# Two-layer graph network kernel: scratch placement of the tile-number iota, and Pool and PE ordering at the hand-over to the attention edge loop

A Trainium2 kernel in raw Bass, reviewed for correctness before it was run.

## The reference

~~~python
import numpy as np
import jax
import jax.numpy as jnp
def _softmax(x, axis=-1):
    return jax.nn.softmax(x, axis=axis)
def _gelu(x):
    return jax.nn.gelu(x, approximate=True)
def _silu(x):
    return jax.nn.silu(x)
def _sigmoid(x):
    return jax.nn.sigmoid(x)
def _layernorm(x, axis=-1, eps=1e-05):
    m = jnp.mean(x, axis=axis, keepdims=True)
    v = jnp.var(x, axis=axis, keepdims=True)
    return (x - m) / jnp.sqrt(v + eps)
def _scatter_add(tgt, idx, src, axis=0):
    return tgt.at[idx].add(src)
def _segment_sum(src, seg, n):
    return jax.ops.segment_sum(src, seg, n)
kernel_name = 'mk_gnn_resnorm_d2_gnn_r8_7e9587'
def setup_inputs(seed: int=0):
    np.random.seed(seed)
    _w = jnp.asarray
    def _rec_inputs():
        import jax
        import jax.numpy as jnp
        _gk = jax.random.key(seed)
        x = -0.0001006 + 1 * jax.random.normal(jax.random.fold_in(_gk, 1), (12500, 96), jnp.float32)
        _s = jax.random.randint(jax.random.fold_in(_gk, 2), (100000,), 0, 12500, jnp.int32)
        _d = jax.random.randint(jax.random.fold_in(_gk, 3), (100000,), 0, 12500, jnp.int32)
        _loop = jnp.arange(12500, dtype=jnp.int32)
        src = jnp.concatenate([_s, _d, _loop])
        dst = jnp.concatenate([_d, _s, _loop])
        _o = jnp.argsort(dst, stable=True)
        src = src[_o]
        dst = dst[_o]
        edge_attr_96 = 5.93493e-05 + 1.00006 * jax.random.normal(jax.random.fold_in(_gk, 12), (212500, 96), jnp.float32)
        return (x, src, dst, edge_attr_96)
    x, src, dst, edge_attr_96 = _rec_inputs()
    def _L0_gnn_setup():
        import jax, jax.numpy as jnp
        import numpy as np
        EPS = 1e-07
        BETA = 1.0
        key = jax.random.key(seed)
        k1, k2, k3, k4 = jax.random.split(key, 4)
        N, E, D_IN, D_OUT = (6250, 100000, 96, 96)
        feat = jax.random.normal(k1, (N, D_IN), dtype=jnp.float32)
        src = jax.random.randint(k2, (E,), 0, N, dtype=jnp.int32)
        dst = jax.random.randint(k3, (E,), 0, N, dtype=jnp.int32)
        W = jax.random.normal(k4, (D_IN, D_OUT), dtype=jnp.float32) / np.sqrt(D_IN)
        b = jnp.zeros((D_OUT,), dtype=jnp.float32)
        return {'feat': feat, 'src': src, 'dst': dst, 'W': W, 'b': b}
    _L0_gnn_all = _L0_gnn_setup()
    _L0_gnn_in = {k: v for k, v in _L0_gnn_all.items() if k in ('W', 'b')}
    del _L0_gnn_all
    def _L1_gnn_setup():
        import jax, jax.numpy as jnp
        import numpy as np
        N_NODES = 6250
        N_EDGES = 100000
        IN_DIM = 96
        NUM_HEADS = 8
        HEAD_DIM = IN_DIM // NUM_HEADS
        key = jax.random.key(seed)
        ks = jax.random.split(key, 11)
        s = 1.0 / np.sqrt(IN_DIM)
        return {'x': jax.random.normal(ks[0], (N_NODES, IN_DIM), dtype=jnp.float32), 'edge_index': jax.random.randint(ks[1], (2, N_EDGES), 0, N_NODES, dtype=jnp.int64), 'edge_attr': jax.random.normal(ks[2], (N_EDGES, IN_DIM), dtype=jnp.float32), 'Wq': jax.random.normal(ks[3], (IN_DIM, IN_DIM), dtype=jnp.float32) * s, 'bq': jax.random.normal(ks[4], (IN_DIM,), dtype=jnp.float32) * s, 'Wk': jax.random.normal(ks[5], (IN_DIM, IN_DIM), dtype=jnp.float32) * s, 'bk': jax.random.normal(ks[6], (IN_DIM,), dtype=jnp.float32) * s, 'We': jax.random.normal(ks[7], (IN_DIM, IN_DIM), dtype=jnp.float32) * s, 'be': jax.random.normal(ks[8], (IN_DIM,), dtype=jnp.float32) * s, 'Wv': jax.random.normal(ks[9], (IN_DIM, IN_DIM), dtype=jnp.float32) * s, 'bv': jax.random.normal(ks[10], (IN_DIM,), dtype=jnp.float32) * s}
    _L1_gnn_all = _L1_gnn_setup()
    _L1_gnn_in = {k: v for k, v in _L1_gnn_all.items() if k in ('Wq', 'bq', 'Wk', 'bk', 'We', 'be', 'Wv', 'bv')}
    del _L1_gnn_all
    return {'x': x, 'src': src, 'dst': dst, 'edge_attr_96': edge_attr_96, 'L0_gnn_W': _L0_gnn_in['W'], 'L0_gnn_b': _L0_gnn_in['b'], 'L1_gnn_Wq': _L1_gnn_in['Wq'], 'L1_gnn_bq': _L1_gnn_in['bq'], 'L1_gnn_Wk': _L1_gnn_in['Wk'], 'L1_gnn_bk': _L1_gnn_in['bk'], 'L1_gnn_We': _L1_gnn_in['We'], 'L1_gnn_be': _L1_gnn_in['be'], 'L1_gnn_Wv': _L1_gnn_in['Wv'], 'L1_gnn_bv': _L1_gnn_in['bv']}
def reference(x, src, dst, edge_attr_96, L0_gnn_W, L0_gnn_b, L1_gnn_Wq, L1_gnn_bq, L1_gnn_Wk, L1_gnn_bk, L1_gnn_We, L1_gnn_be, L1_gnn_Wv, L1_gnn_bv):
    import jax
    import jax.numpy as jnp
    def _L0_gnn_ref(feat, src, dst, W, b):
        import jax, jax.numpy as jnp
        import numpy as np
        EPS = 1e-07
        BETA = 1.0
        N = feat.shape[0]
        m = jax.nn.relu(feat[src]) + EPS
        logits = BETA * m
        seg_max = jax.ops.segment_max(logits, dst, num_segments=N)
        ex = jnp.exp(logits - seg_max[dst])
        denom = jax.ops.segment_sum(ex, dst, num_segments=N)
        a = ex / denom[dst]
        msg = jax.ops.segment_sum(a * m, dst, num_segments=N)
        feats = feat + msg
        return feats @ W + b
    def _L1_gnn_ref(x, edge_index, edge_attr, Wq, bq, Wk, bk, We, be, Wv, bv):
        import jax, jax.numpy as jnp
        import numpy as np
        N_NODES = 6250
        N_EDGES = 100000
        IN_DIM = 96
        NUM_HEADS = 8
        HEAD_DIM = IN_DIM // NUM_HEADS
        N = x.shape[0]
        H, D = (NUM_HEADS, HEAD_DIM)
        Q_h = (x @ Wq + bq).reshape(N, H, D)
        K_h = (x @ Wk + bk).reshape(N, H, D)
        V_h = (x @ Wv + bv).reshape(N, H, D)
        E = (edge_attr @ We + be).reshape(-1, H, D)
        src_idx = edge_index[0]
        dst_idx = edge_index[1]
        src = K_h[src_idx]
        dest = Q_h[dst_idx]
        score = src * dest / jnp.sqrt(jnp.asarray(D, x.dtype))
        score = score * E
        score = jnp.exp(jnp.clip(score.sum(-1, keepdims=True), -5.0, 5.0))
        msg = V_h[src_idx] * score
        wV = jax.ops.segment_sum(msg, dst_idx, num_segments=N)
        Z = jax.ops.segment_sum(score, dst_idx, num_segments=N)
        h_out = wV / (Z + 1e-06)
        return h_out.reshape(N, H * D)
    edge_index = jnp.stack([src, dst])
    x = _layernorm(x + _L0_gnn_ref(x, src, dst, L0_gnn_W, L0_gnn_b), axis=-1)
    x = _layernorm(x + _L1_gnn_ref(x, edge_index, edge_attr_96, L1_gnn_Wq, L1_gnn_bq, L1_gnn_Wk, L1_gnn_bk, L1_gnn_We, L1_gnn_be, L1_gnn_Wv, L1_gnn_bv), axis=-1)
    return x
_drawn_inputs = setup_inputs
def setup_inputs(seed=0):
    import zlib
    import numpy as np
    out = dict(_drawn_inputs(seed))
    spreads = {'L0_gnn_b': (0.0, 0.1)}
    factors = {}
    for name, (base, spread) in spreads.items():
        noise = np.random.default_rng([zlib.crc32(name.encode()), seed]).standard_normal(out[name].shape)
        drawn = base * np.exp(spread * noise) if base else spread * noise
        out[name] = jnp.asarray(drawn.astype(out[name].dtype))
    for name, factor in factors.items():
        out[name] = (out[name] * factor).astype(out[name].dtype)
    return out
~~~

## The kernel before

This version failed with a data race:

~~~text
RaceCondition: Single-core race (core 0)
WRITE(sums) without proper synchronization with prior op READ(sums) which is DVE instruction #2, but this WRITE is only synchronized with DVE instructions through #0.
Prior Instruction I-1642 : DVE TensorCopy wait:S[s_dve]>=1 out=[dt.float32@onehot_set:[[2048, 128], [1, 1661]]] in=[dt.int32@sums_set+14480:[[18816, 128], [1, 1661]]]  update:S[s_dve]++1
Current Instruction I-452 :  PL TensorScalarPtr wait:S[s_xin5]>=16 out=[dt.float32@sums_set+13536:[[18816, 128], [192, 14], [1, 96]]] in=[dt.float32@xs_set+6720:[[9408, 128], [1, 1344]], 0, 0.0000001] op0=AluOpType.max reverse0=False op1=AluOpType.add reverse1=False apply_transpose=False is_tensor_scalar_addr=False is_scalar_tensor_tensor=False is_tensor_tensor_scan=False negate_second_output=False  update:S[s_m]++1
~~~

~~~python
from contextlib import ExitStack
import concourse.bass as bass
from concourse import mybir
from concourse.alu_op_type import AluOpType as ALU
FP32 = mybir.dt.float32
I32 = mybir.dt.int32
U16 = mybir.dt.uint16
BF16 = mybir.dt.bfloat16
ACT = mybir.ActivationFunctionType
AX = mybir.AxisListType
DVE_ENGINE = mybir.EngineType.DVE
PE_ENGINE = mybir.EngineType.PE
SP_ENGINE = mybir.EngineType.SP
P = 128
NODES, EDGES, D, HEADS = 12500, 212500, 96, 8
HD = D // HEADS
NT = -(-NODES // P)
ET = -(-EDGES // P)
LAST_ROWS = NODES - (NT - 1) * P
G = 4
RING = 4
BODY = G * RING
TURNS = -(-(ET + NT - 1) // BODY)
SCOLS = -(-((TURNS + 1) * BODY) // P)
STEPS = SCOLS * P
W0 = 2 * D
W1 = D + HEADS
C = 7
CHUNKS = NT // C
BLOCKS = 7
BT = NT // BLOCKS
TINY = 1e-37
EPS_MSG, EPS_LN, EPS_Z, CLIP = 1e-7, 1e-5, 1e-6, 5.0
def build(nc, x, ids, dst_last, edge_t, w0, wqkv, we, out):
    ctx = ExitStack()
    with ctx:
        def sb(name, shape, dt=FP32):
            return ctx.enter_context(nc.sbuf_tensor(name, shape, dt))
        def ps(name, shape, dt=FP32):
            return ctx.enter_context(nc.psum_tensor(name, shape, dt))
        def sem(name):
            return ctx.enter_context(nc.semaphore(name))
        table0 = nc.dram_tensor("table0", (NT * P, W0), FP32, kind="Internal").ap()
        table1 = nc.dram_tensor("table1", (NT * P, 2 * D), FP32, kind="Internal").ap()
        steps_dram = nc.dram_tensor("steps_dram", (4, STEPS), I32, kind="Internal").ap()
        xs = sb("xs", [P, NT, D])
        sums = sb("sums", [P, NT * W0])
        qs = sb("qs", [P, NT * D])
        rows = sb("rows", [P, RING, G, W0])
        onehot = sb("onehot", [P, RING, G, P])
        score = sb("score", [P, G, HEADS])
        idx = sb("idx", [P, RING, G], I32)
        src_t = sb("src_t", [P, STEPS], U16)
        rel_t = sb("rel_t", [P, STEPS], BF16)
        step_tab = sb("step_tab", [4, STEPS], I32)
        iota_n = sb("iota_n", [P, P])
        ident = sb("ident", [P, P])
        w0_sb = sb("w0_sb", [D + 1, D])
        wqkv_sb = sb("wqkv_sb", [D + 1, 3 * D])
        we_sb = sb("we_sb", [D + 1, D])
        xt = sb("xt", [D + 1, 2, C * P])
        ys = sb("ys", [P, 2, C, D])
        bn = sb("bn", [P, C, 6])
        mv = sb("mv", [P, C, 2])
        std = sb("std", [P, C])
        scale = sb("scale", [P, 2, C, 2])
        zr = sb("zr", [P, 2, C, HEADS])
        xmax = sb("xmax", [P, BLOCKS])
        gmax = sb("gmax", [P, 3])
        used = [0]
        def carve(home, shape, dt=FP32, parts=P):
            n = 1
            for c in shape:
                n *= c
            t = home[0:parts, used[0]:used[0] + n]
            used[0] += n
            if dt != FP32:
                t = t.bitcast(dt)
            if len(shape) == 2:
                t = t.rearrange("p (a b) -> p a b", b=shape[1])
            if len(shape) == 3:
                t = t.rearrange("p (a b c) -> p a b c", b=shape[1], c=shape[2])
            return t
        ids_g = carve(qs, [SCOLS, 2 * P], I32)
        rel_s = carve(qs, [SCOLS, P])
        src_s = carve(qs, [SCOLS, P])
        hit = carve(qs, [ET])
        small = carve(qs, [5, SCOLS])
        pack = carve(qs, [4, SCOLS])
        pack_i = carve(qs, [P], I32, 4 * SCOLS)
        step_i = carve(qs, [SCOLS], I32)
        iota_p = carve(qs, [P], I32)
        iota_s = carve(qs, [SCOLS], I32)
        assert used[0] <= NT * D
        last_i = rows[:, :, :, :].rearrange("p a b c -> p (a b c)")[:, 0:ET].bitcast(I32)
        end_step = onehot[:, :, :, :].rearrange("p a b c -> p (a b c)")[:, 0:ET]
        used[0] = NT * W1
        ea = carve(sums, [RING, G, P], parts=D + 1)
        onehot_t = carve(sums, [2, G, P])
        vals = carve(sums, [2, G, W1])
        prod = carve(sums, [G, D])
        iota_e = carve(sums, [ET], I32)
        assert used[0] <= NT * W0
        sums0 = sums[:, :].rearrange("p (k c) -> p k c", c=W0)
        sums1 = sums[:, 0:NT * W1].rearrange("p (k c) -> p k c", c=W1)
        kv_ring = rows[:, :, :, :].rearrange("p a b c -> p (a b c)")[:, 0:2 * C * 2 * D].rearrange(
            "p (a k c) -> p a k c", a=2, c=2 * D)
        feat = onehot[:, :, :, :].rearrange("p a b c -> p (a b c)")[:, 0:2 * C * D].rearrange(
            "p (a k c) -> p a k c", a=2, c=D)
        banks = ps("banks", [P, 8, 512])
        flat = banks[:, :, :].rearrange("p a b -> p (a b)")
        ps_sum0 = [banks[:, 2 * b:2 * b + 2, :].rearrange("p a (c d) -> p a c d", d=256) for b in range(2)]
        ps_tr = flat[0:D, 0:C * P]
        ps_qn = banks[:, 0:2, :]
        ps_h = banks[:, 2:4, :]
        ps_kv = banks[:, 4:8, :]
        ps_e = [banks[:, b, 0:G * D] for b in range(2)]
        ps_q = [banks[:, 2 + b, 0:G * D] for b in range(2)]
        ps_t = banks[:, 4, :].rearrange("p (a b) -> p a b", b=P)
        ps_sum1 = [banks[:, 5 + b, 0:G * W1].rearrange("p (a b) -> p a b", b=W1) for b in range(2)]
        ps_misc = banks[:, 7, :]
        s_last = sem("s_last")
        s_x = [sem(f"s_xin{b}") for b in range(BLOCKS)]
        s_w = sem("s_w")
        s_iota = sem("s_iota")
        s_dve = sem("s_dve")
        s_step = sem("s_step")
        s_ids = sem("s_ids")
        s_tin = sem("s_tin")
        s_tps = sem("s_tps")
        s_tcp = sem("s_tcp")
        s_pack = sem("s_pack")
        s_tab = sem("s_tab")
        s_gm = sem("s_gm")
        s_gall = sem("s_gall")
        s_gneg = sem("s_gneg")
        s_m = sem("s_m")
        s_exp0 = sem("s_exp0")
        s_t0 = sem("s_t0")
        s_t0w = [sem(f"s_t0w{b}") for b in range(BLOCKS)]
        s_slot = sem("s_slot")
        s_rows = [sem(f"s_rows{r}") for r in range(RING)]
        s_hot = sem("s_hot")
        s_sum = sem("s_sum")
        s_add = sem("s_add")
        s_fch = sem("s_fch")
        s_feat = sem("s_feat")
        s_ftr = sem("s_ftr")
        s_ft = sem("s_ft")
        s_h = sem("s_h")
        s_y = sem("s_y")
        s_bn = sem("s_bn")
        s_ag = sem("s_ag")
        s_var = sem("s_var")
        s_std = sem("s_std")
        s_rec = sem("s_rec")
        s_scale = sem("s_scale")
        s_x1 = sem("s_x1")
        s_xcp = sem("s_xcp")
        s_ytr = sem("s_ytr")
        s_yt = sem("s_yt")
        s_qkv = sem("s_qkv")
        s_qcp = sem("s_qcp")
        s_kvcp = sem("s_kvcp")
        s_kvw = [sem(f"s_kvw{r}") for r in range(2)]
        s_zero = sem("s_zero")
        s_ones = sem("s_ones")
        s_slot1 = sem("s_slot1")
        s_rows1 = [sem(f"s_rows1_{r}") for r in range(RING)]
        s_ea = [sem(f"s_ea{r}") for r in range(RING)]
        s_hot1 = sem("s_hot1")
        s_tr = sem("s_tr")
        s_trc = sem("s_trc")
        s_eu = sem("s_eu")
        s_qe = sem("s_qe")
        s_mid = sem("s_mid")
        s_clip = sem("s_clip")
        s_exp1 = sem("s_exp1")
        s_vals = sem("s_vals")
        s_sum1 = sem("s_sum1")
        s_add1 = sem("s_add1")
        s_zch = sem("s_zch")
        s_out1 = sem("s_out1")
        s_y1 = sem("s_y1")
        s_bn1 = sem("s_bn1")
        s_ag1 = sem("s_ag1")
        s_var1 = sem("s_var1")
        s_std1 = sem("s_std1")
        s_rec1 = sem("s_rec1")
        s_scale1 = sem("s_scale1")
        s_y2 = sem("s_y2")
        s_out = [sem(f"s_stored{b}") for b in range(2)]
        nodes = "(k p) c -> p k c"
        why = "the step table is clamped to the tiles when it is made"
        def step_values(engine, row, at, top):
            return nc.values_load_multi_w_load_instructions(
                step_tab[row:row + 1, bass.ds(at, G)], engines=[engine], min_val=0, max_val=top,
                skip_runtime_bounds_check_because=why)[1]
        def chunk_loop(engine, part):
            part(0, 0, 0, True, 0)
            part(1, 1, 0, True, 1)
            with engine.Fori(0, (CHUNKS - 2) // 2) as i:
                for b in range(2):
                    part(i * 2 + (2 + b), b, i + 1, True, 2)
            part(CHUNKS, 0, CHUNKS // 2, False, 2)
            part(CHUNKS + 1, 1, CHUNKS // 2, False, 3)
        block = ctx.enter_context(nc.Block())
        @block.sync
        def _(sp):
            sp.dma_start(last_i, dst_last.to_broadcast([P, ET])).then_inc(s_last, 16)
            for b in range(BLOCKS):
                sp.dma_start(xs[:, b * BT:(b + 1) * BT, :],
                             x[b * BT * P:(b + 1) * BT * P].rearrange(nodes, p=P)).then_inc(s_x[b], 16)
            sp.dma_start(w0_sb[:, :], w0).then_inc(s_w, 16)
            sp.dma_start(wqkv_sb[:, :], wqkv).then_inc(s_w, 16)
            sp.dma_start(we_sb[:, :], we).then_inc(s_w, 16)
            for b in range(BLOCKS):
                sp.wait_ge(s_t0, b + 1)
                sp.dma_start(table0[b * BT * P:(b + 1) * BT * P].rearrange(nodes, p=P),
                             sums0[:, b * BT:(b + 1) * BT]).then_inc(s_t0w[b], 16)
            sp.wait_ge(s_pack, 1)
            sp.dma_start(steps_dram.rearrange("q (j s) -> (q j) s", s=P), pack_i).then_inc(s_tab, 16)
            sp.wait_ge(s_tab, 16)
            sp.dma_start(step_tab[:, :], steps_dram).then_inc(s_tab, 16)
            with sp.Fori(0, CHUNKS // 2) as i:
                for b in range(2):
                    sp.wait_ge(s_kvcp, i * 2 + (b + 1))
                    sp.dma_start(table1[bass.ds(i * (2 * C * P) + b * C * P, C * P)].rearrange(nodes, p=P),
                                 kv_ring[:, b]).then_inc(s_kvw[b], 16)
            def load_edges(at, r):
                for u, tile in enumerate(step_values(SP_ENGINE, 3, at, ET - 1)):
                    sp.dma_start(ea[0:D, r, u, :],
                                 edge_t[bass.ds(tile, 1)].rearrange("a c e -> (a c) e")).then_inc(s_ea[r], 16)
            sp.wait_ge(s_ones, 1)
            for r in range(RING):
                load_edges(r * G, r)
            with sp.Fori(0, TURNS) as i:
                for r in range(RING):
                    sp.wait_ge(s_eu, i * RING + (r + 1))
                    load_edges(i * BODY + (BODY + r * G), r)
            for r in range(RING):
                sp.wait_ge(s_ea[r], 16 * G * (TURNS + 1))
            with sp.Fori(0, CHUNKS // 2 - 1) as i:
                for b in range(2):
                    sp.wait_ge(s_y2, i * 2 + (b + 1))
                    sp.dma_start(out[bass.ds(i * (2 * C * P) + b * C * P, C * P)].rearrange(nodes, p=P),
                                 ys[:, b]).then_inc(s_out[b], 16)
            at = (CHUNKS - 2) * C * P
            sp.wait_ge(s_y2, CHUNKS - 1)
            sp.dma_start(out[at:at + C * P].rearrange(nodes, p=P), ys[:, 0]).then_inc(s_out[0], 16)
            sp.wait_ge(s_y2, CHUNKS)
            sp.dma_start(out[at + C * P:(NT - 1) * P].rearrange(nodes, p=P), ys[:, 1, 0:C - 1]).then_inc(s_out[1], 16)
            sp.dma_start(out[(NT - 1) * P:NODES], ys[0:LAST_ROWS, 1, C - 1]).then_inc(s_out[1], 16)
            sp.wait_ge(s_out[0], 16 * CHUNKS // 2)
            sp.wait_ge(s_out[1], 16 * (CHUNKS // 2 + 1))
        @block.gpsimd
        def _(pool):
            pool.iota(iota_e, pattern=[[1, ET]], base=0, channel_multiplier=0).then_inc(s_iota, 1)
            pool.iota(iota_p, pattern=[[1, P]], base=0, channel_multiplier=0).then_inc(s_iota, 1)
            pool.iota(iota_s, pattern=[[P, SCOLS]], base=0, channel_multiplier=1).then_inc(s_iota, 1)
            pool.wait_ge(s_iota, 3)
            pool.memset(xt[D:D + 1, :, :], 1.0).then_inc(s_iota, 1)
            pool.wait_ge(s_iota, 4)
            pool.memset(ident[:, :], 1.0).then_inc(s_iota, 1)
            pool.wait_ge(s_iota, 5)
            pool.affine_select(out=ident[:, :], in_=ident[:, :], compare_op=ALU.is_equal, fill=0.0,
                               base=0, pattern=[[-1, P]], channel_multiplier=1).then_inc(s_iota, 1)
            def messages(b):
                pool.wait_ge(s_x[b], 16)
                pool.tensor_scalar(sums0[:, b * BT:(b + 1) * BT, D:W0], xs[:, b * BT:(b + 1) * BT], 0.0, EPS_MSG,
                                   ALU.max, ALU.add).then_inc(s_m, 1)
            for b in range(BLOCKS):
                messages(b)
            pool.wait_ge(s_gm, 1)
            pool.partition_all_reduce(gmax[:, 1:2], gmax[:, 0:1], P, bass.bass_isa.ReduceOp.max).then_inc(s_gall, 1)
            pool.wait_ge(s_step, 1)
            for j in range(SCOLS):
                pool.indirect_dma_start(out=ids_g[:, j, :], out_offset=None, in_=ids,
                                        in_offset=bass.IndirectOffsetOnAxis(ap=step_i[:, j:j + 1], axis=0)
                                        ).then_inc(s_ids, 16)
            for b in range(BLOCKS):
                pool.wait_ge(s_t0w[b], 16)
            with pool.Fori(0, TURNS) as i:
                for r in range(RING):
                    pool.wait_ge(s_slot, i * RING + (r + 1))
                    pool.nop(nofuse=True)
                    for u in range(G):
                        pool.indirect_dma_start(out=rows[:, r, u, :], out_offset=None, in_=table0,
                                                in_offset=bass.IndirectOffsetOnAxis(ap=idx[:, r, u:u + 1], axis=0)
                                                ).then_inc(s_rows[r], 16)
            def keep(c, b):
                pool.wait_ge(s_x1, c + 1)
                pool.nop(nofuse=True)
                pool.tensor_copy(xs[:, bass.ds(c * C, C), :], ys[:, b]).then_inc(s_xcp, 1)
            with pool.Fori(0, CHUNKS // 2 - 1) as i:
                for b in range(2):
                    keep(i * 2 + b, b)
            pool.wait_ge(s_feat, CHUNKS)
            pool.memset(sums[:, 0:NT * W1], 0.0).then_inc(s_zero, 1)
            pool.memset(ea[D:D + 1, :, :, :], 1.0).then_inc(s_ones, 1)
            for b in range(2):
                pool.wait_ge(s_x1, CHUNKS - 1 + b)
                pool.tensor_copy(xs[:, (CHUNKS - 2 + b) * C:(CHUNKS - 1 + b) * C, :], ys[:, b]).then_inc(s_xcp, 1)
            for b in range(2):
                pool.wait_ge(s_kvw[b], 16 * (CHUNKS // 2))
            with pool.Fori(0, TURNS) as i:
                for r in range(RING):
                    pool.wait_ge(s_slot1, i * RING + (r + 1))
                    pool.nop(nofuse=True)
                    for u in range(G):
                        pool.indirect_dma_start(out=rows[:, r, u, :], out_offset=None, in_=table1,
                                                in_offset=bass.IndirectOffsetOnAxis(ap=idx[:, r, u:u + 1], axis=0)
                                                ).then_inc(s_rows1[r], 16)
            with pool.Fori(0, CHUNKS // 2) as i:
                for b in range(2):
                    pool.wait_ge(s_out1, i * 2 + (b + 1))
                    pool.nop(nofuse=True)
                    pool.tensor_tensor(ys[:, b], ys[:, b], xs[:, bass.ds(i * (2 * C) + b * C, C), :],
                                       ALU.add).then_inc(s_y1, 1)
        @block.tensor
        def _(pe):
            pe.wait_ge(s_iota, 6)
            for c in range(2 * SCOLS // 4 + 1):
                if c < 2 * SCOLS // 4:
                    pe.wait_ge(s_tin, 1 + (4 * c >= SCOLS))
                    if c:
                        pe.wait_ge(s_tcp, c)
                    for u in range(4):
                        n = 4 * c + u
                        m = rel_s[:, n, :] if n < SCOLS else src_s[:, n - SCOLS, :]
                        last = nc.tensor.transpose(ps_misc[:, u * P:(u + 1) * P], m, ident[:, :])
                    last.then_inc(s_tps, 1)
                else:
                    pe.wait_ge(s_tcp, c)
                    nc.tensor.transpose(ps_misc[0:4 * SCOLS, 0:P], pack[:, :, :].rearrange("p q j -> p (q j)"),
                                        ident[:, :]).then_inc(s_tps, 1)
            with pe.Fori(0, TURNS) as i:
                for r in range(RING):
                    pe.wait_ge(s_hot, i * RING + (r + 1))
                    pe.wait_ge(s_rows[r], i * (16 * G) + 16 * G)
                    for u in range(G):
                        last = nc.tensor.matmul(ps_sum0[r % 2][:, u // 2, u % 2, 0:W0], onehot[:, r, u, :],
                                                rows[:, r, u, :], start=True, stop=True)
                    last.then_inc(s_sum, 1)
            def products(c, b, half, enters, behind):
                if enters:
                    pe.wait_ge(s_feat, c + 1)
                    if behind >= 2:
                        pe.wait_ge(s_qcp, c - 1)
                    for u in range(C):
                        last = nc.tensor.transpose(ps_tr[:, u * P:(u + 1) * P], feat[:, b, u, :], ident[:, :])
                    last.then_inc(s_ftr, 1)
                    pe.wait_ge(s_ft, c + 1)
                    if behind >= 1:
                        pe.wait_ge(s_y, c)
                    for u in range(C):
                        last = nc.tensor.matmul(ps_h[:, u // 4, (u % 4) * D:(u % 4 + 1) * D],
                                                xt[:, 0, u * P:(u + 1) * P], w0_sb[:, :], start=True, stop=True)
                    last.then_inc(s_h, 1)
                if behind in (1, 2):
                    pe.wait_ge(s_x1, c)
                    if not enters:
                        pe.wait_ge(s_qcp, c - 1)
                    for u in range(C):
                        last = nc.tensor.transpose(ps_tr[:, u * P:(u + 1) * P], ys[:, 1 - b, u, :], ident[:, :])
                    last.then_inc(s_ytr, 1)
                    pe.wait_ge(s_yt, c)
                    if behind >= 2:
                        pe.wait_ge(s_kvcp, c - 1)
                    for u in range(C):
                        node = xt[:, 1, u * P:(u + 1) * P]
                        nc.tensor.matmul(ps_qn[:, u // 4, (u % 4) * D:(u % 4 + 1) * D], node, wqkv_sb[:, 0:D],
                                         start=True, stop=True)
                        last = nc.tensor.matmul(ps_kv[:, u // 2, (u % 2) * 2 * D:(u % 2 + 1) * 2 * D], node,
                                                wqkv_sb[:, D:3 * D], start=True, stop=True)
                    last.then_inc(s_qkv, 1)
            pe.wait_ge(s_w, 48)
            chunk_loop(pe, products)
            def scores_ahead(at, r, n, turn):
                pe.wait_ge(s_hot1, n)
                for u in range(G):
                    last = nc.tensor.transpose(ps_t[:, u, :], onehot[:, r, u, :], ident[:, :])
                last.then_inc(s_tr, 1)
                pe.wait_ge(s_ea[r], turn)
                for u in range(G):
                    last = nc.tensor.matmul(ps_e[r % 2][:, u * D:(u + 1) * D], ea[:, r, u, :], we_sb[:, :],
                                            start=True, stop=True)
                last.then_inc(s_eu, 1)
                offs = step_values(PE_ENGINE, 2, at, (NT - 1) * D)
                pe.wait_ge(s_trc, n)
                for u in range(G):
                    last = nc.tensor.matmul(ps_q[r % 2][:, u * D:(u + 1) * D], onehot_t[:, r % 2, u, :],
                                            qs[:, bass.ds(offs[u], D)], start=True, stop=True)
                last.then_inc(s_qe, 1)
            def sum_values(r, n):
                pe.wait_ge(s_vals, n)
                for u in range(G):
                    last = nc.tensor.matmul(ps_sum1[r % 2][:, u, :], onehot[:, r, u, :], vals[:, r % 2, u, :],
                                            start=True, stop=True)
                last.then_inc(s_sum1, 1)
            pe.wait_ge(s_tab, 32)
            pe.wait_ge(s_ones, 1)
            scores_ahead(0, 0, 1, 16 * G)
            for r in range(RING):
                if r:
                    sum_values(r - 1, r)
                scores_ahead((r + 1) * G, (r + 1) % RING, r + 2, 16 * G * (1 + (r == RING - 1)))
            with pe.Fori(1, TURNS) as i:
                for r in range(RING):
                    sum_values((r - 1) % RING, i * RING + r)
                    scores_ahead(i * BODY + (r + 1) * G, (r + 1) % RING, i * RING + (r + 2),
                                 i * (16 * G) + 16 * G * (1 + (r == RING - 1)))
            sum_values(RING - 1, TURNS * RING)
        @block.scalar
        def _(act):
            act.wait_ge(s_gneg, 1)
            for b in range(BLOCKS):
                act.wait_ge(s_m, b + 1)
                nc.scalar.activation(sums0[:, b * BT:(b + 1) * BT, 0:D], sums0[:, b * BT:(b + 1) * BT, D:W0],
                                     ACT.Exp, bias=gmax[:, 2:3]).then_inc(s_exp0, 1)
            def chunk(c, b, half, enters, behind):
                if behind in (1, 2):
                    act.wait_ge(s_var, c)
                    nc.scalar.activation(std[:, :], mv[:, :, 1], ACT.Sqrt).then_inc(s_std, 1)
                if enters:
                    act.wait_ge(s_ftr, c + 1)
                    nc.scalar.copy(xt[0:D, 0, :], ps_tr).then_inc(s_ft, 1)
                if behind in (1, 2):
                    act.wait_ge(s_scale, c)
                    for u in range(C):
                        y = ys[:, 1 - b, u, :]
                        last = nc.scalar.activation(y, y, ACT.Identity, bias=scale[:, 1 - b, u, 1:2],
                                                    scale=scale[:, 1 - b, u, 0:1])
                    last.then_inc(s_x1, 1)
                    act.wait_ge(s_ytr, c)
                    nc.scalar.copy(xt[0:D, 1, :], ps_tr).then_inc(s_yt, 1)
                    act.wait_ge(s_qkv, c)
                    kv = kv_ring[:, 1 - b]
                    if behind == 2:
                        act.wait_ge(s_kvw[b], half * 16)
                    nc.scalar.copy(kv[:, 0:6, :].rearrange("p (a k) c -> p a (k c)", a=3), ps_kv[:, 0:3, 0:4 * D])
                    nc.scalar.copy(kv[:, 6, :], ps_kv[:, 3, 0:2 * D]).then_inc(s_kvcp, 1)
            chunk_loop(act, chunk)
            def copy_onehot(b, n):
                act.wait_ge(s_tr, n)
                nc.scalar.copy(onehot_t[:, b, :, :], ps_t[:, :, :]).then_inc(s_trc, 1)
            copy_onehot(0, 1)
            with act.Fori(0, TURNS) as i:
                for r in range(RING):
                    copy_onehot((r + 1) % 2, i * RING + (r + 2))
                    act.wait_ge(s_clip, i * RING + (r + 1))
                    nc.scalar.activation(vals[:, r % 2, :, D:W1], score[:, :, :], ACT.Exp).then_inc(s_exp1, 1)
            def norm(c, b):
                act.wait_ge(s_var1, c + 1)
                nc.scalar.activation(std[:, :], mv[:, :, 1], ACT.Sqrt).then_inc(s_std1, 1)
                act.wait_ge(s_scale1, c + 1)
                for u in range(C):
                    y = ys[:, b, u, :]
                    last = nc.scalar.activation(y, y, ACT.Identity, bias=scale[:, b, u, 1:2], scale=scale[:, b, u, 0:1])
                last.then_inc(s_y2, 1)
            with act.Fori(0, CHUNKS // 2) as i:
                for b in range(2):
                    norm(i * 2 + b, b)
        @block.vector
        def _(dve):
            chain = [0]
            def link(ins):
                chain[0] += 1
                ins.then_inc(s_dve, 1)
                dve.wait_ge(s_dve, chain[0])
            V = nc.vector
            cnt, kf, pen, kc = small[:, 0, :], small[:, 1, :], small[:, 2, :], small[:, 3, :]
            stepf = small[:, 4, :]
            dve.wait_ge(s_last, 16)
            dve.wait_ge(s_iota, 6)
            link(V.tensor_scalar(last_i, last_i, 7, None, ALU.logical_shift_right))
            link(V.tensor_copy(end_step, iota_e))
            link(V.tensor_tensor(end_step, end_step, last_i, ALU.add))
            V.tensor_copy(iota_n[:, :], iota_p)
            link(V.tensor_copy(stepf, iota_s))
            def count_ended(j):
                link(V.tensor_scalar(hit, end_step, stepf[:, j:j + 1], None, ALU.is_lt, ALU.add,
                                     accum_out=cnt[:, j:j + 1]))
            for j in range(4):
                count_ended(j)
            for b in range(BLOCKS):
                dve.wait_ge(s_x[b], 16)
                last = V.tensor_reduce(xmax[:, b:b + 1], xs[:, b * BT:(b + 1) * BT, :], AX.XY, ALU.max)
                if b == 3:
                    for j in range(4, 7):
                        count_ended(j)
            link(last)
            V.tensor_reduce(gmax[:, 0:1], xmax[:, :], AX.X, ALU.max).then_inc(s_gm, 1)
            for j in range(7, 10):
                count_ended(j)
            dve.wait_ge(s_gall, 1)
            link(V.tensor_scalar(gmax[:, 1:2], gmax[:, 1:2], 0.0, EPS_MSG, ALU.max, ALU.add))
            V.tensor_scalar(gmax[:, 2:3], gmax[:, 1:2], -1.0, None, ALU.mult).then_inc(s_gneg, 1)
            for j in range(10, SCOLS):
                count_ended(j)
            link(V.tensor_tensor(kf, stepf, cnt, ALU.subtract))
            link(V.tensor_scalar(pen, cnt, float(ET), 1.0e6, ALU.is_ge, ALU.mult))
            link(V.tensor_scalar(pack[:, 3, :], cnt, float(ET - 1), None, ALU.min))
            V.tensor_copy(step_i, pack[:, 3, :]).then_inc(s_step, 1)
            link(V.tensor_scalar(kc, kf, float(NT - 1), None, ALU.min))
            V.tensor_scalar(pack[:, 0, :], kc, float(W0), None, ALU.mult)
            V.tensor_scalar(pack[:, 1, :], kc, float(W1), None, ALU.mult)
            V.tensor_scalar(pack[:, 2, :], kc, float(D), None, ALU.mult)
            link(V.tensor_scalar(kf, kf, float(P), None, ALU.mult))
            link(V.tensor_tensor(kf, kf, pen, ALU.add))
            for b in range(BLOCKS):
                dve.wait_ge(s_exp0, b + 1)
                t = sums0[:, b * BT:(b + 1) * BT]
                V.tensor_tensor(t[:, :, D:W0], t[:, :, D:W0], t[:, :, 0:D], ALU.mult).then_inc(s_t0, 1)
            dve.wait_ge(s_ids, 16 * SCOLS)
            for j in range(SCOLS):
                last = V.tensor_scalar(rel_s[:, j, :], ids_g[:, j, P:2 * P], kf[:, j:j + 1], None, ALU.subtract)
            last.then_inc(s_tin, 1)
            V.tensor_copy(src_s, ids_g[:, :, 0:P]).then_inc(s_tin, 1)
            for c in range(2 * SCOLS // 4):
                dve.wait_ge(s_tps, c + 1)
                for half in range(2):
                    n = 4 * c + 2 * half
                    t = rel_t if n < SCOLS else src_t
                    at = (n if n < SCOLS else n - SCOLS) * P
                    last = V.tensor_copy(t[:, at:at + 2 * P], ps_misc[:, half * 2 * P:(half + 1) * 2 * P])
                last.then_inc(s_tcp, 1)
            dve.wait_ge(s_tps, 2 * SCOLS // 4 + 1)
            V.tensor_copy(pack_i, ps_misc[0:4 * SCOLS, 0:P]).then_inc(s_pack, 1)
            def fill_slot(at, r, s):
                V.tensor_copy(idx[:, r, :], src_t[:, bass.ds(at, G)] if not isinstance(at, int) else src_t[:, at:at + G]
                              ).then_inc(s, 1)
            def make_onehot(at, r, u, n, s):
                rel = rel_t[:, bass.ds(at, n)] if not isinstance(at, int) else rel_t[:, at:at + n]
                ins = V.tensor_tensor(onehot[:, r, u:u + n, :], iota_n[:, :].unsqueeze(1).to_broadcast([P, n, P]),
                                      rel.unsqueeze(2).to_broadcast([P, n, P]), ALU.is_equal)
                if s is not None:
                    ins.then_inc(s, 1)
            for r in range(RING):
                fill_slot(r * G, r, s_slot)
            for r in range(2):
                make_onehot(r * G, r, 0, G, s_hot)
            for b in range(BLOCKS):
                dve.wait_ge(s_t0w[b], 16)
                last = V.memset(sums0[:, b * BT:(b + 1) * BT], 0.0)
            last.then_inc(s_add, 1)
            dve.wait_ge(s_tab, 32)
            with dve.Fori(0, TURNS) as i:
                for r in range(RING):
                    offs = step_values(DVE_ENGINE, 0, i * BODY + r * G, (NT - 1) * W0)
                    dve.wait_ge(s_sum, i * RING + (r + 1))
                    fill_slot(i * BODY + (BODY + r * G), r, s_slot)
                    for u in range(G):
                        dve.wait_ge(s_add, i * BODY + (r * G + u + 1))
                        acc = sums[:, bass.ds(offs[u], W0)]
                        V.tensor_tensor(acc, acc, ps_sum0[r % 2][:, u // 2, u % 2, 0:W0], ALU.add).then_inc(s_add, 1)
                        make_onehot(i * BODY + ((r + 2) * G + u), (r + 2) % RING, u, 1, s_hot if u == G - 1 else None)
            dve.wait_ge(s_add, TURNS * BODY + 1)
            def statistics(b, c, s_in, s_bn, s_ag, s_var):
                def stats():
                    dve.wait_ge(s_in, c)
                    for u in range(C):
                        last = V.bn_stats(bn[:, u, :], ys[:, b, u, :])
                    last.then_inc(s_bn, 1)
                def aggregate():
                    dve.wait_ge(s_bn, c)
                    dve.nop(nofuse=True)
                    for u in range(C):
                        last = V.bn_aggr(mv[:, u, :], bn[:, u, :])
                    last.then_inc(s_ag, 1)
                def variance():
                    dve.wait_ge(s_ag, c)
                    V.tensor_scalar(mv[:, :, 1], mv[:, :, 1], EPS_LN, None, ALU.add).then_inc(s_var, 1)
                return stats, aggregate, variance
            def scales(b, c, s_std, s_rec, s_scale):
                dve.wait_ge(s_std, c)
                V.reciprocal(scale[:, b, :, 0], std[:, :]).then_inc(s_rec, 1)
                dve.wait_ge(s_rec, c)
                V.scalar_tensor_tensor(out=scale[:, b, :, 1], in0=mv[:, :, 0], scalar=-1.0, in1=scale[:, b, :, 0],
                                       op0=ALU.mult, op1=ALU.mult).then_inc(s_scale, 1)
            def nothing():
                pass
            def chunk(c, b, half, enters, behind):
                if behind >= 2:
                    dve.wait_ge(s_qkv, c - 1)
                    at = (c - 2) * (C * D)
                    q = ((lambda lo, n: qs[:, at + lo:at + lo + n]) if isinstance(c, int) else
                         (lambda lo, n: qs[:, bass.ds(at + lo, n)]))
                    V.tensor_scalar(q(0, 4 * D), ps_qn[:, 0, 0:4 * D], float(HD) ** -0.5, None, ALU.mult)
                    V.tensor_scalar(q(4 * D, 3 * D), ps_qn[:, 1, 0:3 * D], float(HD) ** -0.5, None,
                                    ALU.mult).then_inc(s_qcp, 1)
                stats = aggregate = variance = nothing
                if behind in (1, 2):
                    dve.wait_ge(s_h, c)
                    if behind == 2:
                        dve.wait_ge(s_xcp, c - 1)
                    at = c - 1
                    for lo, hi in ((0, 4), (4, C)):
                        last = V.tensor_tensor(ys[:, 1 - b, lo:hi, :], tiles(xs, at * C + lo, hi - lo),
                                               ps_h[:, lo // 4, 0:(hi - lo) * D].rearrange("p (a b) -> p a b", b=D),
                                               ALU.add)
                    last.then_inc(s_y, 1)
                    stats, aggregate, variance = statistics(1 - b, c, s_y, s_bn, s_ag, s_var)
                f = feat[:, b]
                if enters:
                    n = c * 3
                    t = tiles(sums0, c * C, C)
                    V.tensor_scalar(f, t[:, :, 0:D], TINY, None, ALU.max).then_inc(s_fch, 1)
                stats()
                if enters:
                    dve.wait_ge(s_fch, n + 1)
                    V.reciprocal(f, f).then_inc(s_fch, 1)
                aggregate()
                if enters:
                    dve.wait_ge(s_fch, n + 2)
                    V.tensor_tensor(f, f, t[:, :, D:W0], ALU.mult).then_inc(s_fch, 1)
                variance()
                if enters:
                    dve.wait_ge(s_fch, n + 3)
                    V.tensor_tensor(f, f, tiles(xs, c * C, C), ALU.add).then_inc(s_feat, 1)
                if behind in (1, 2):
                    scales(1 - b, c, s_std, s_rec, s_scale)
            def tiles(t, k, n):
                return t[:, k:k + n, :] if isinstance(k, int) else t[:, bass.ds(k, n), :]
            chunk_loop(dve, chunk)
            V.memset(zr[:, :, :, :], 0.0).then_inc(s_add1, 1)
            dve.wait_ge(s_zero, 1)
            def add_sums(at, r, n, done):
                offs = step_values(DVE_ENGINE, 1, at, (NT - 1) * W1)
                def add(u):
                    if u == 0:
                        dve.wait_ge(s_sum1, n)
                    dve.wait_ge(s_add1, done + (u + 1))
                    acc = sums[:, bass.ds(offs[u], W1)]
                    V.tensor_tensor(acc, acc, ps_sum1[r % 2][:, u, :], ALU.add).then_inc(s_add1, 1)
                return add
            def group(at, r, n, turn, before, mid):
                add = before or (lambda u: None)
                dve.wait_ge(s_rows1[r], turn)
                dve.wait_ge(s_qe, n)
                V.tensor_tensor(prod[:, :, :], rows[:, r, :, 0:D], ps_q[r % 2].rearrange("p (a b) -> p a b", b=D),
                                ALU.mult).then_inc(s_mid, 1)
                add(0)
                dve.wait_ge(s_mid, mid + 1)
                V.tensor_tensor(prod[:, :, :], prod[:, :, :], ps_e[r % 2].rearrange("p (a b) -> p a b", b=D),
                                ALU.mult).then_inc(s_mid, 1)
                add(1)
                dve.wait_ge(s_mid, mid + 2)
                V.tensor_reduce(score[:, :, :], prod[:, :, :].rearrange("p a (h d) -> p (a h) d", d=HD), AX.X,
                                ALU.add).then_inc(s_mid, 1)
                add(2)
                dve.wait_ge(s_mid, mid + 3)
                V.tensor_scalar(score[:, :, :], score[:, :, :], -CLIP, CLIP, ALU.max, ALU.min).then_inc(s_clip, 1)
                add(3)
                make_onehot(at + 2 * G, (r + 2) % RING, 0, G, s_hot1)
                dve.wait_ge(s_exp1, n)
                V.tensor_tensor(vals[:, r % 2, :, 0:D].rearrange("p a (h d) -> p a h d", d=HD),
                                rows[:, r, :, D:2 * D].rearrange("p a (h d) -> p a h d", d=HD),
                                vals[:, r % 2, :, D:W1].unsqueeze(3).to_broadcast([P, G, HEADS, HD]),
                                ALU.mult).then_inc(s_vals, 1)
                fill_slot(at + BODY, r, s_slot1)
            for r in range(RING):
                fill_slot(r * G, r, s_slot1)
            for r in range(2):
                make_onehot(r * G, r, 0, G, s_hot1)
            for r in range(RING):
                group(r * G, r, r + 1, 16 * G, add_sums((r - 1) * G, r - 1, r, (r - 1) * G) if r else None, 3 * r)
            with dve.Fori(1, TURNS) as i:
                for r in range(RING):
                    group(i * BODY + r * G, r, i * RING + (r + 1), i * (16 * G) + 16 * G,
                          add_sums(i * BODY + (r - 1) * G, (r - 1) % RING, i * RING + r, i * BODY + (r - 1) * G),
                          i * (3 * RING) + 3 * r)
            add = add_sums(TURNS * BODY - G, RING - 1, TURNS * RING, TURNS * BODY - G)
            for u in range(G):
                add(u)
            dve.wait_ge(s_add1, TURNS * BODY + 1)
            def end_chunk(c, b, half, enters, behind):
                stats = aggregate = variance = nothing
                if behind in (1, 2):
                    stats, aggregate, variance = statistics(1 - b, c, s_y1, s_bn1, s_ag1, s_var1)
                if enters:
                    t = tiles(sums1, c * C, C)
                    n = c * 2
                    V.tensor_scalar(zr[:, b], t[:, :, D:W1], EPS_Z, None, ALU.add).then_inc(s_zch, 1)
                stats()
                if enters:
                    dve.wait_ge(s_zch, n + 1)
                    V.reciprocal(zr[:, b], zr[:, b]).then_inc(s_zch, 1)
                aggregate()
                if enters:
                    dve.wait_ge(s_zch, n + 2)
                    if behind == 2:
                        dve.wait_ge(s_out[b], half * 16)
                    V.tensor_tensor(ys[:, b].rearrange("p k (h d) -> p k h d", d=HD),
                                    t[:, :, 0:D].rearrange("p k (h d) -> p k h d", d=HD),
                                    zr[:, b].unsqueeze(3).to_broadcast([P, C, HEADS, HD]), ALU.mult).then_inc(s_out1, 1)
                variance()
                if behind in (1, 2):
                    scales(1 - b, c, s_std1, s_rec1, s_scale1)
            chunk_loop(dve, end_chunk)
def kernel(x, src, dst, edge_attr_96, L0_gnn_W, L0_gnn_b, L1_gnn_Wq, L1_gnn_bq, L1_gnn_Wk, L1_gnn_bk,
           L1_gnn_We, L1_gnn_be, L1_gnn_Wv, L1_gnn_bv):
    import numpy as np
    import concourse.bacc as bacc
    from concourse.bass_utils import run_bass_kernel_spmd
    x, src, dst, edge, w0, b0, wq, bq, wk, bk, we, be, wv, bv = (
        np.asarray(a) for a in (x, src, dst, edge_attr_96, L0_gnn_W, L0_gnn_b, L1_gnn_Wq, L1_gnn_bq, L1_gnn_Wk,
                                L1_gnn_bk, L1_gnn_We, L1_gnn_be, L1_gnn_Wv, L1_gnn_bv))
    x_pad = np.concatenate([x, np.zeros((NT * P - NODES, D), x.dtype)])
    src = np.concatenate([src, np.zeros(ET * P - EDGES, src.dtype)]).reshape(ET, P)
    dst = np.concatenate([dst, np.full(ET * P - EDGES, NT * P - 1, dst.dtype)]).reshape(ET, P)
    edge = np.concatenate([edge, np.zeros((ET * P - EDGES, D), edge.dtype)])
    arrays = {
        "in_x": x_pad,
        "in_ids": np.concatenate([src, dst], axis=1),
        "in_dst_last": dst[:, P - 1].reshape(1, ET),
        "in_edge_t": edge.reshape(ET, P, D).transpose(0, 2, 1),
        "in_w0": np.concatenate([w0, b0[None]]),
        "in_wqkv": np.concatenate([np.concatenate([wq, wk, wv], axis=1), np.concatenate([bq, bk, bv])[None]]),
        "in_we": np.concatenate([we, be[None]]),
    }
    arrays = {k: np.ascontiguousarray(v) for k, v in arrays.items()}
    nc = bacc.Bacc("TRN2", target_bir_lowering=False, num_devices=1)
    aps = [nc.dram_tensor(k, v.shape, mybir.dt.from_np(v.dtype), kind="ExternalInput").ap()
           for k, v in arrays.items()]
    out = nc.dram_tensor("out", (NODES, D), FP32, kind="ExternalOutput").ap()
    build(nc, *aps, out)
    return run_bass_kernel_spmd(nc, [arrays], core_ids=[0]).results[0]["out"]
~~~

## The change

The kernel runs two graph layers with residual layernorms over 12500 nodes and 212500 sorted edges. It gathers source rows by indirect DMA, sums into node blocks with one-hot matmuls, and orders all engines by hand with semaphores. This version takes `iota_e` out of `sums` and lays it over `hit` in `qs`, so Pool can write messages into `sums` while DVE still reads the tile numbers. It also makes Pool wait for its own zero and ones fills. PE now waits until all K/V and Q copies have left PSUM before the edge loop reuses those banks.

~~~diff
--- before.py
+++ after.py
@@ -84,8 +84,9 @@
         ids_g = carve(qs, [SCOLS, 2 * P], I32)
         rel_s = carve(qs, [SCOLS, P])
         src_s = carve(qs, [SCOLS, P])
         hit = carve(qs, [ET])
+        iota_e = hit.bitcast(I32)
         small = carve(qs, [5, SCOLS])
         pack = carve(qs, [4, SCOLS])
         pack_i = carve(qs, [P], I32, 4 * SCOLS)
         step_i = carve(qs, [SCOLS], I32)
@@ -98,9 +99,8 @@
         ea = carve(sums, [RING, G, P], parts=D + 1)
         onehot_t = carve(sums, [2, G, P])
         vals = carve(sums, [2, G, W1])
         prod = carve(sums, [G, D])
-        iota_e = carve(sums, [ET], I32)
         assert used[0] <= NT * W0
         sums0 = sums[:, :].rearrange("p (k c) -> p k c", c=W0)
         sums1 = sums[:, 0:NT * W1].rearrange("p (k c) -> p k c", c=W1)
         kv_ring = rows[:, :, :, :].rearrange("p a b c -> p (a b c)")[:, 0:2 * C * 2 * D].rearrange(
@@ -296,9 +296,11 @@
                 for b in range(2):
                     keep(i * 2 + b, b)
             pool.wait_ge(s_feat, CHUNKS)
             pool.memset(sums[:, 0:NT * W1], 0.0).then_inc(s_zero, 1)
+            pool.wait_ge(s_zero, 1)
             pool.memset(ea[D:D + 1, :, :, :], 1.0).then_inc(s_ones, 1)
+            pool.wait_ge(s_ones, 1)
             for b in range(2):
                 pool.wait_ge(s_x1, CHUNKS - 1 + b)
                 pool.tensor_copy(xs[:, (CHUNKS - 2 + b) * C:(CHUNKS - 1 + b) * C, :], ys[:, b]).then_inc(s_xcp, 1)
             for b in range(2):
@@ -399,8 +401,10 @@
                                             start=True, stop=True)
                 last.then_inc(s_sum1, 1)
             pe.wait_ge(s_tab, 32)
             pe.wait_ge(s_ones, 1)
+            pe.wait_ge(s_kvcp, CHUNKS)
+            pe.wait_ge(s_qcp, CHUNKS)
             scores_ahead(0, 0, 1, 16 * G)
             for r in range(RING):
                 if r:
                     sum_values(r - 1, r)
~~~

## The check

The check is the build for the chip, then a run in the instruction-level simulator with its race detector on. The run must end, and the outputs must be finite and agree with the reference within bounds. The ways it can end:

A. it passes
B. a data race: two accesses to the same memory (SBUF, PSUM or DRAM) that nothing orders, a PSUM bank conflict among them
C. a semaphore race: a wait that different increments can meet, or an increment or clear that is not ordered with a wait and can change what the wait sees
D. deadlock or hang: instructions wait on each other for ever, whether the build finds the cycle, the simulator stops, or the run times out
E. NaN or inf turns up in an output or on the way
F. wrong values: finite, but they differ from the reference by more than the check allows
G. a read of memory that was never written or still holds another tile's data, or an access out of bounds
H. the build refuses the kernel: no space, an operand or instruction that the hardware rules do not allow, or a check of the builder such as low-precision accumulation
I. the chip stops the program with an error

## The review, before the run

**Moved iota.** `iota_e = hit.bitcast(I32)` covers 1661 columns of `qs`. The carve ends at 9239 of 9408 columns, and removing the old carve leaves `sums` scratch ending at 14480 of 18816. Pool writes it first, and DVE reads it after `dve.wait_ge(s_iota, 6)`. The first overwrite is `count_ended(0)`, after `link(V.tensor_copy(end_step, iota_e))` has waited on `s_dve`. Nothing else touches `hit` until the Q copies, so the reported pair no longer shares memory.

**PSUM at the edge loop.** `ps_t` is bank 4, `ps_sum1` is banks 5 and 6, `ps_e` is banks 0 and 1, `ps_q` is banks 2 and 3.
- Earlier readers in the chunk loop are ACT on `ps_tr` (0–1) and `ps_kv` (4–7) and DVE on `ps_qn` (0–1) and `ps_h` (2–3). The Trainium skill (PSUM — Partial Sum Buffer) says two engines on one bank and quadrant collide.
- `s_kvcp` rises at c=1..14 and `s_qcp` at c=2..15. Both reach 14, so the new PE waits are met exactly.
- DVE's last `ps_h` read precedes its last `s_qcp`. No cycle: neither count depends on PE's edge loop.

**PSUM in the loops.**
- Phase 1: the `s_hot` for group g comes after the adds of g-2, which frees that bank pair.
- Edge loop: `scores_ahead(g+1)` follows `sum_values(g-1)`, so DVE has finished `ps_e` and `ps_q` of g-1.
- `ps_t` is single, and `s_trc` guards it.

**Counts.** TURNS=110, so there are 440 groups.
- `s_add` and `s_add1` end at 1+1760=1761, as waited.
- PE scores 441 groups; `s_hot1` reaches 442, ACT makes 441 copies, and each `s_ea[r]` gets 64·111=7104.
- The highest step column is 1775 of 1792.
- `s_out` ends at 112 and 128, as waited.

**`kv_ring`.** ACT writes half `1-b` but waits on `s_kvw[b]`, which looks wrong. At c it waits for chunk c-2's store. The needed chunk c-3 store was waited for one trip earlier, so it is only stricter than necessary.

**Transposes at c=3.** n=14 and 15 read `src_s` with only `s_tin >= 1`. `pe.wait_ge(s_tcp, 3)` follows the `src_s` copy in DVE order, so the read is ordered.

**`step_tab` on SP.** SP never waits for `s_tab >= 32`. DVE does, before any `s_feat`; SP then waits on `s_kvcp` and `s_ones`, which descend from it.

**Last `keep`.** `s_xcp` reaches 14 and nobody waits for 14.
- DVE rewrites `ys[:, 1]` in `end_chunk(1)` only after `stats()` waits for `s_y1 >= 1`, a later Pool instruction.
- Pool's own read of `xs` chunk 13 follows `s_out1 >= 14`, which carries `s_y1 >= 13`.

**Other reuse.**
- `sums` is zeroed after `s_feat >= 14`, when DVE's last read is done; DVE adds only after `s_zero`.
- `ea` loads follow `s_ones`.
- `feat` over `onehot` is guarded by `s_h`; `rows` after `kv_ring` by both `s_kvw` totals.
- `idx` is refilled only after the gathers' semaphores.
- `vals` and `onehot_t` are freed through `s_tr`, `score` through `s_exp1`.

**DVE chains.** The Trainium skill (VectorE: DVE Perf Modes) says a same-engine read after write needs a semaphore. `link`, `s_fch`, `s_mid`, `s_bn`/`s_ag`/`s_rec` and `s_zch` supply one.

**Numerics.** `rel` in bf16 is exact through 256, so the one-hot match is right; indices below 12544 fit U16. Steps past 1757 get a 1e6 penalty and match nothing. Empty padded nodes use 1/1e-37, finite, times 0. The global maximum replaces the segment maximum with a spread small enough for fp32.

**Least trust.** The hand-over from the chunk loop to the edge loop, where several orderings hold only through chains of other engines' waits.

Chances: A 0.68, B 0.13, C 0.02, D 0.03, E 0.02, F 0.06, G 0.03, H 0.02, I 0.01.

Forecast: A.

## The result

The version passed the check.

## Why

**The tile-number iota.** The earlier run decides this place. It stopped on a Pool write to `sums` at 13536 against a DVE read of 1661 int32 columns from 14480. That write is `messages(5)`: 5·14·192 + 96 = 13536, and its block ends at 16128, inside the old `iota_e`. Pool waited only on `pool.wait_ge(s_x[b], 16)`, which says nothing about DVE.

Now `iota_e = hit.bitcast(I32)` lies in `qs`, columns 7168 to 8829. `dve.wait_ge(s_iota, 6)` orders the read after Pool's iota. `link(V.tensor_copy(end_step, iota_e))` finishes before `count_ended(0)` first writes `hit`. The message writes alone fill 96 of every 192 columns through all 98·192 = 18816 columns of `sums`, and 1661 columns in a row cannot avoid them, so another offset inside `sums` would have met the same unordered writes. The exp writes fill the other columns, but `act.wait_ge(s_gneg, 1)` already puts them after DVE's read. A first use of `hit` ahead of that copy would have destroyed the tile numbers.

**PSUM at the edge loop.** The first PE work there writes `ps_t`, bank 4. ACT's last two copies of `ps_kv` read banks 4 to 6 and then bank 7, and `s_kvcp` rises on the second. Counted through the code, PE's other waits do not cover those copies. `s_hot1` descends from DVE, which waited on `s_qkv` and `s_zero` but not on ACT's copies. SP's edge loads do follow `s_kvcp`, but `pe.wait_ge(s_ea[r], turn)` stands after the four transposes. `pe.wait_ge(s_kvcp, CHUNKS)` therefore carries the order.

ACT posts `s_kvcp` at c=1 to 14, so 14 is reached. A wait for 15 would hang, and a wait for 13 would leave the last copy open. Neither was run, nor was this version without the wait.

`pe.wait_ge(s_qcp, CHUNKS)` is also met, at c=15. It is probably implied by `s_hot1`, because DVE issues the Q copies before those one-hots.

**No cycle from the new waits.** The work behind both counts needs `s_qkv` at 14. PE posts it inside `chunk_loop(pe, products)`, ahead of the waits in code order. The Pool waits on `s_zero` and `s_ones` follow Pool's own increments. DVE's c=14 then needs `s_xcp >= 13`, the first copy after those waits, and that copy, behind `pool.wait_ge(s_feat, CHUNKS)` which DVE's trip 13 meets, itself waits only for `s_x1 >= 13`, posted by ACT in trip 13.

**The zero fill.** Pool clears columns 0 to 10192 of `sums` after `pool.wait_ge(s_feat, CHUNKS)`, when DVE has read the last chunk. DVE adds only after `dve.wait_ge(s_zero, 1)`. The ones row of `ea` starts at 10192, so the two fills do not overlap.

**Loop totals.** `s_add` and `s_add1` reach 1 + 110·16 = 1761, the value awaited. The look-ahead stops at column 1775 of 1792.

**Not settled.** The earlier run ended at its first race, so it does not show whether the PE or Pool waits were also needed. Three edits were made together and no run leaves out just one of them. No byte overlap was found that the two new Pool waits must guard. The margin of the numeric comparison is not shown.

## On a chip

The pass shows that the simulator's race detector found no unordered pair and that the values fit the bounds; it does not show the same on a chip, where real engine timing comes in. This rests on the code alone, since no chip run is shown.

## The review in hindsight

The forecast was right. The deciding step was to follow the new home of `iota_e` through its whole life: Pool's write, the `s_iota` wait, the linked copy, and only then the first write of `hit`. The second was the bank list at the edge loop, with `s_kvcp` and `s_qcp` counted to 14.

Two gaps are real, though neither changed the outcome. The review showed that the PE waits can be met, but not which one is needed. Asking what else orders ACT's last `ps_kv` copies before the first `ps_t` transpose would have shown that `s_kvcp` does the work and `s_qcp` is probably redundant. It also never addressed the two new Pool waits directly; both wait on increments made one line earlier by the same engine.

The apparent wrong half in `act.wait_ge(s_kvw[b], half * 16)` was rightly worked out with trip numbers instead of being called a fault.

## What to carry to other kernels

When scratch is laid over another buffer to end a race, list every reader and writer of the new home and check that waits keep each of them from falling between the first write of the scratch and its last read. In the old home here no offset was safe, because the other engine's unordered strided writes ran through the whole buffer with gaps too short for the scratch. Where one phase takes over the PSUM banks of another, name each bank's last reader and check that a wait on it stands before the first write, not merely before some later instruction of the new phase.
